# A change to a kernel

A Trainium2 kernel in raw Bass. Each change is traced through the code before it is run; then its result is given, and at the end why.

## The kernel

This version passes the check below. Parts that the changes do not touch are left out, as marked.

~~~python
from contextlib import ExitStack
import concourse.bass as bass
from concourse import mybir
F32 = mybir.dt.float32
BF16 = mybir.dt.bfloat16
I32 = mybir.dt.int32
ALU = mybir.AluOpType
ACT = mybir.ActivationFunctionType
AX = mybir.AxisListType
P = 128
LN_EPS = 1e-5
RMS_EPS = 1e-12
TINY = 1e-37
INF = 1e30
PAD_D2 = 1e35
def gated_stack(nc, x, ctx_in, g_xattn, g_ffn, gamma_x, gamma_slot, slot_embeds, w1, w2, Wc, bc,
                eW1, eb1, eW2, eb2, gate_w, gate_b, temperature, out):
    B, S, D = x.shape
    L = ctx_in.shape[1]
    LPB = P // B
    C = LPB - 1
    N = L // C
    R = N + 1
    STEPS = S + C - 1
    TT = B // 2
    SP = P // 2
    NS, NT, _ = slot_embeds.shape
    SLOTS = NS * NT
    KS = SLOTS // P
    HID = w1.shape[1]
    Q = HID // P
    E = eW1.shape[0]
    assert D == P and C * N == L and B * LPB == P and S <= SP
    LAST_KEY = 4 * L + 8
    assert LAST_KEY < 2 * 8192
    TG = 5
    GPB = C // TG
    NG = B * GPB
    HALVES = ((0, 8), (8, C))
    DG = 5
    DSPANS = [(0, 1), (1, DG)] + [(n, n + DG) for n in range(DG, STEPS, DG)]
    ND = len(DSPANS)
    SPANS = [(DG * n, DG * n + DG) for n in range(STEPS // DG - 1)] + [(STEPS - DG, STEPS - 2), (STEPS - 2, STEPS)]
    NSP = len(SPANS)
    SMALL_AT = 2
    EXIT = 8192.0
    TIE = 2.0 ** -60
    RING = 6
    KEYS_A = 14
    WARM_AT = 8
    KEYS_WARM, MASK_WARM, NORM_WARM = 20, 7, (1, 1, 6)
    TAIL_C = 4
    XT_BANKS = {2: (5, 6, 7, 0), 3: (0, 1, 2, 3), 4: (0, 1, 2, 3)}
    H_BANKS = (5, 6, 7, 4)
    LAST_BANKS = (3, 6, 7, 2)
    START_WARM = 10
    ACT_SQ = 5
    POOL_SQ = 8
    with ExitStack() as stack:
        def sb(name, shape, dt=F32):
            return stack.enter_context(nc.sbuf_tensor(name, shape, dt))
        def sem(name):
            return stack.enter_context(nc.semaphore(name))
        ctx_n = sb("ctx_n", [P, B * C, D])
        region_x = sb("region_x", [P, B * L])
        ctx_t = region_x[:, :].rearrange("p (g n) -> p g n", n=N)
        move_w = region_x[:, 0:STEPS * R // 2].bitcast(BF16).rearrange("p (s n) -> p s n", n=R)
        moves = region_x[:, STEPS * R // 2:STEPS * R // 2 + RING * DG * N].bitcast(BF16)\
            .rearrange("p (h r n) -> p h r n", h=2, r=RING * DG)
        up_r, side_r = moves[:, 0, :, :], moves[:, 1, :, :]
        ew1_s = region_x[:, 7072:7072 + E * HID].rearrange("p (e f) -> p e f", e=E)
        disp_e = region_x[:, 0:KS * B * SP].rearrange("p (k b s) -> p k b s", k=KS, b=B)
        comb_e = region_x[:, 2048:2048 + TT * SLOTS].rearrange("p (t n) -> p t n", t=TT)
        xw_s = region_x[:, 4096:4096 + TT * HID].rearrange("p (t f) -> p t f", t=TT)
        ht_s = region_x[:, 0:2 * Q * B * SP].rearrange("p (r q n) -> p r q n", r=2, q=Q)
        region_d = sb("region_d", [P, STEPS * P])
# ... lines 77 to 79 left out
        acc_t = region_d[:, 0:B * SP]
        part_t = region_d[:, 1024:1024 + 2 * B * SP].rearrange("p (r n) -> p r n", r=2)
        wt_b = region_d[:, 4096:4096 + E * B * S].rearrange("p (e n) -> p e n", e=E)
        wt_t = region_d[0:E, 512:512 + TT * P]
        disp_t = region_d[:, 0:TT * SLOTS].rearrange("p (t n) -> p t n", t=TT)
        comb_t = region_d[:, 2048:2048 + KS * B * SP].rearrange("p (k n) -> p k n", k=KS)
        NHR = 4
# ... lines 87 to 93 left out
        wt_rows = nc.dram_tensor("wt_rows", (E, B * S), F32).ap()
        x_s = sb("x_s", [P, TT, D])
# ... lines 96 to 107 left out
        ident = sb("ident", [P, P])
# ... lines 109 to 127 left out
        row4b = sb("row4b", [P, C])
        csum_g = sb("csum_g", [P, B, GPB])
        csum = sb("csum", [P, B])
        csum_b = sb("csum_b", [P, B, SP])
        gx_b = sb("gx_b", [P, 2])
        gf_b = sb("gf_b", [P, 2])
        tgx = sb("tgx", [P, 2])
        tgf = sb("tgf", [P, 2])
        tgr = sb("tgr", [P, TT])
        gam_x = sb("gam_x", [P, 1])
        gam_s = sb("gam_s", [P, 1])
        se_n = sb("se_n", [P, KS, D])
        se_sq = sb("se_sq", [P, KS])
        se_r = sb("se_r", [P, KS])
        se_t = sb("se_t", [P, SLOTS])
        w1_s = sb("w1_s", [P, HID])
        w2_s = sb("w2_s", [P, Q, D])
        wc_n = sb("wc_n", [P, 2, D])
        wc_t = sb("wc_t", [P, 2, D])
        bc_s = sb("bc_s", [1, D])
        b1_n = sb("b1_n", [E * Q, P])
        b1_t = sb("b1_t", [P, E * Q])
        b2_s = sb("b2_s", [E, D])
        gw_s = sb("gw_s", [P, E])
        gb_b = sb("gb_b", [P, E])
        temp_s = sb("temp_s", [P, 1])
        rtemp = sb("rtemp", [P, 1])
        d_max = sb("d_max", [P, KS, B])
        d_sum = sb("d_sum", [P, KS, B])
        d_inv = sb("d_inv", [P, KS, B])
        c_nmax = sb("c_nmax", [P, TT])
        c_sum = sb("c_sum", [P, TT])
        c_inv = sb("c_inv", [P, TT])
        gates = sb("gates", [P, TT, E])
        top = sb("top", [P, TT, 8])
        top_i = sb("top_i", [P, TT, 8], mybir.dt.uint32)
        top_f = sb("top_f", [P, TT, 2])
        e_iota = sb("e_iota", [P, E])
        gdiff = sb("gdiff", [P, TT])
        gexp = sb("gexp", [P, TT])
        gden = sb("gden", [P, TT])
        wgt = sb("wgt", [P, 2, TT])
        wt1 = sb("wt1", [P, TT, E])
        wt2 = sb("wt2", [P, TT, E])
        wt = sb("wt", [P, TT, E])
        ps = stack.enter_context(nc.psum_tensor("ps", [P, 8, 512], F32))
# ... lines 174 to 184 left out
        dve_c = sem("dve_c")
# ... lines 186 to 190 left out
        small_ps = sem("small_ps")
        small_up = sem("small_up")
# ... lines 193 to 228 left out
        lc_exp = sem("lc_exp")
        d_inv_up = sem("d_inv_up")
        disp_ps = sem("disp_ps")
        disp_up = sem("disp_up")
        comb_ps = sem("comb_ps")
        comb_up = sem("comb_up")
        h_ps = sem("h_ps")
        h_up = sem("h_up")
        z_up = sem("z_up")
        y_ps = sem("y_ps")
        y_up = sem("y_up")
        hy_used = sem("hy_used")
        f0_ps = sem("f0_ps")
        f0_used = sem("f0_used")
        xa_ps = sem("xa_ps")
        g_ps = sem("g_ps")
        gd_up = sem("gd_up")
        ge_up = sem("ge_up")
        wt_up = sem("wt_up")
        wtt_ps = sem("wtt_ps")
        wtt_up = sem("wtt_up")
        b2_ps = sem("b2_ps")
        eh_ps = sem("eh_ps")
        eh_up = sem("eh_up")
        eo_ps = sem("eo_ps")
        eo_up = sem("eo_up")
        fin_up = sem("fin_up")
        wt_in = [sem(f"wt_in{e}") for e in range(E)]
        wt_out = sem("wt_out")
        fin_ps = sem("fin_ps")
        pads2 = sem("pads2")
        aa_pool = sem("aa_pool")
        sq_up = sem("sq_up")
        aa_act = sem("aa_act")
        under_up = sem("under_up")
        acc_up = sem("acc_up")
        se_sum = sem("se_sum")
        se_root = sem("se_root")
        g_in = sem("g_in")
        se_in = sem("se_in")
        w12_in = sem("w12_in")
        relu_up = sem("relu_up")
        def bank(i):
            return ps[:, i, :]
        keys_b = bank(0)[:, 0:B * (S + 1)].rearrange("p (b s) -> p b s", b=B)
        keys_u = bank(6)[:, 0:B * (S + 1)].rearrange("p (b s) -> p b s", b=B)
        def tokens(ap):
            return ap.rearrange("p (b s) -> p b s", b=B)[:, :, 0:S]
        def lane(b, c):
            return LPB * b + 1 + c
        QUARTER = N // 32 * 32
        def ring(s):
            return s % (RING * DG)
        def spread(at, steps):
            return bank(at)[:, 0:steps * N].rearrange("p (s n) -> p s n", n=N)
        def diagonal(b, c0, c1, row0, row1):
            base = prod[row0:row1, c0, lane(b, c0):lane(b, c0) + 1]
            return bass.AP(tensor=base.tensor, offset=base.offset,
                           ap=[list(base.ap[0]), [P + 1, c1 - c0], [P, S]])
        SMALL_ALL = 16 * 9
        CONSTS = 6
        SIGN_LAG, EXIT_LAG, WEIGH_LAG = 4, 5, 6
        Z_BANKS, W_BANKS = (3, 4), (6, 7)
        def slot_tile(n):
            return n // (2 * KS), n % 2, n // 2 % KS
        block = stack.enter_context(nc.Block())
        @block.sync
        def _(sp):
            sp.wait_ge(zeroed, 1)
            for h in range(2):
                sp.dma_start(x_s[SP * h:SP * h + S, :, :],
                             x[h::2, :, :].rearrange("t s d -> s t d")).then_inc(x_in, 16)
            for b in range(B):
                src = ctx_in[b, :, :].rearrange("(c p) d -> p c d", p=N)
                size = C // len(ctx_part[b])
                for j, part in enumerate(ctx_part[b]):
                    for p0, p1 in ((0, 96), (96, N)):
                        sp.dma_start(ctx_n[p0:p1, C * b + size * j:C * b + size * (j + 1), :],
                                     src[p0:p1, size * j:size * (j + 1), :]).then_inc(part, 16)
                if b == 1:
                    sp.dma_start(se_n[:, :, :], slot_embeds.rearrange("e t d -> (e t) d").rearrange("(k p) d -> p k d", p=P))\
                       .then_inc(se_in, 16)
            sp.dma_start(w1_s[:, :], w1).then_inc(w12_in, 16)
            sp.dma_start(w2_s[:, :, :], w2.rearrange("(q p) d -> p q d", p=P)).then_inc(w12_in, 16)
            sp.dma_start(gx_b[:, :], g_xattn.unsqueeze(0).to_broadcast([P, 2])).then_inc(g_in, 16)
            sp.dma_start(gf_b[:, :], g_ffn.unsqueeze(0).to_broadcast([P, 2])).then_inc(g_in, 16)
            for dst, src in (
                (wc_n[:, :, :], Wc.rearrange("e (h d) -> e h d", h=2)),
                (b1_n[:, :], eb1.rearrange("e (q p) -> (e q) p", p=P)),
                (gam_x[:, :], gamma_x.unsqueeze(1)),
                (gam_s[:, :], gamma_slot.unsqueeze(1)),
                (bc_s[:, :], bc.unsqueeze(0)),
                (b2_s[:, :], eb2),
                (gw_s[:, :], gate_w),
                (gb_b[:, :], gate_b.unsqueeze(0).to_broadcast([P, E])),
                (temp_s[:, :], temperature.unsqueeze(0).to_broadcast([P, 1])),
            ):
                sp.dma_start(dst, src).then_inc(small_in, 16)
            sp.wait_ge(prod_ps, 2 * B)
            sp.dma_start(ew1_s, eW1.rearrange("e d f -> d e f")).then_inc(ew1_in, 16)
            sp.wait_ge(gap_up, STEPS)
            sp.wait_ge(u_up, STEPS)
            sp.dma_start(ew2_s, eW2.rearrange("e (q p) d -> p e q d", p=P)).then_inc(ew2_in, 16)
            sp.wait_ge(wtt_up, 1)
            sp.dma_start(wt_rows.rearrange("e (b s) -> e b s", b=B), tokens(wt_t[:, :])).then_inc(wt_out, 16)
            sp.wait_ge(wt_out, 16)
            for e in range(E):
                sp.dma_start(wt_b[:, e, :], wt_rows[e:e + 1, :].to_broadcast([P, B * S])).then_inc(wt_in[e], 16)
            for t in range(0, TT, 2):
                sp.wait_ge(fin_up, t + 2)
                for h in range(2):
                    sp.dma_start(out[2 * t + h:2 * t + 4:2, :, :].rearrange("t s d -> s t d"),
                                 x_s[SP * h:SP * h + S, t:t + 2, :]).then_inc(out_done, 16)
            sp.wait_ge(out_done, 16 * TT)
        @block.gpsimd
        def _(pool):
            g = nc.gpsimd
            g.memset(eps[:, :], LN_EPS).then_inc(consts, 1)
            g.memset(ident[:, :], 0.0).then_inc(consts, 1)
            g.memset(ones[:, :], 1.0).then_inc(consts, 1)
            pool.wait_ge(consts, 3)
            g.affine_select(out=ident[:, :], in_=ident[:, :], compare_op=ALU.not_equal, fill=1.0, base=0,
                            pattern=[[-1, P]], channel_multiplier=1).then_inc(consts, 1)
            g.iota(lane_i[:, :], pattern=[[0, 1]], base=0, channel_multiplier=1).then_inc(consts, 1)
            g.iota(key_row[:, :], pattern=[[4, N]], base=4 - 4 * N, channel_multiplier=0,
                   allow_small_or_imprecise_dtypes=True).then_inc(consts, 1)
            g.memset(prod[:, 0:C - 1, :], PAD_D2).then_inc(pads, 1)
            g.memset(prod[:, S:STEPS, :], PAD_D2).then_inc(pads, 1)
            g.memset(prod[:, C - 1:S, 0:P:LPB], PAD_D2).then_inc(pads, 1)
            g.memset(turn[:, :], 0.0).then_inc(pads, 1)
            g.memset(tiny[:, :], TINY).then_inc(pads2, 1)
            g.memset(lane_sel[:, :], 0.0).then_inc(pads, 1)
            pool.wait_ge(pads, 5)
            g.affine_select(out=turn[:, :], in_=turn[:, :], compare_op=ALU.not_equal, fill=1.0, base=0,
                            pattern=[[-1, N]], channel_multiplier=1).then_inc(pads, 1)
            pool.wait_ge(pads, 6)
            g.affine_select(out=turn[:, :], in_=turn[:, :], compare_op=ALU.not_equal, fill=1.0, base=-N,
                            pattern=[[0, N]], channel_multiplier=1).then_inc(pads, 1)
            g.affine_select(out=lane_sel[:, :], in_=lane_sel[:, :], compare_op=ALU.not_equal, fill=1.0,
                            base=-1, pattern=[[-LPB, B]], channel_multiplier=1).then_inc(pads2, 1)
            g.iota(nrow4[:, :], pattern=[[-4 * N, C]], base=-4, channel_multiplier=-4,
                   allow_small_or_imprecise_dtypes=True).then_inc(pads2, 1)
            g.iota(row4b[:, :], pattern=[[4 * N, C]], base=6, channel_multiplier=4,
                   allow_small_or_imprecise_dtypes=True).then_inc(pads2, 1)
            g.iota(e_iota[:, :], pattern=[[1, E]], base=0, channel_multiplier=0,
                   allow_small_or_imprecise_dtypes=True).then_inc(pads2, 1)
            for b in range(B):
                for part in ctx_part[b]:
                    pool.wait_ge(part, 32)
                if b >= 2:
                    pool.wait_ge(aa_pool, b - 1)
                if b >= 1:
                    pool.wait_ge(sq_up, b)
                rows = ctx_n[0:N, C * b + ACT_SQ:C * b + ACT_SQ + POOL_SQ, :]
                g.tensor_tensor(squares[0:N, b % 2, :, :], rows, rows, ALU.mult).then_inc(sq_up, 1)
            pool.wait_ge(prod_ps, 2 * B)
            g.memset(move_w[:, :, 0:1], 0.0).then_inc(own_side, 1)
            pool.wait_ge(dist_ps, ND)
            g.memset(mask[0:N, :, :, S:SP], 0.0).then_inc(pads2, 1)
            pool.wait_ge(exp_ps, 2 * TT)
            g.memset(disp_e[:, :, :, S:SP], 0.0).then_inc(pads2, 1)
            pool.wait_ge(hy_used, B * KS)
            pool.wait_ge(f0_used, TT)
            for dst in (acc_t, part_t[:, (E - 1) % 2, :]):
                g.memset(dst.rearrange("p (b s) -> p b s", b=B)[:, :, S:SP], 0.0).then_inc(pads2, 1)
        @block.scalar
        def _(act):
            a = nc.scalar
            def roots(n, h):
                pair = slice(2 * h, 2 * h + 2)
                act.wait_ge(var_up, 4 * (n - 1) + 2 * h + 2)
                if n == 2:
                    a.activation(vr[:, 0, pair], mv[:, pair, 1], ACT.Sqrt)
                a.activation(vr[:, 1, pair], mv[:, pair, 1], ACT.Sqrt, bias=eps[:, 0:1]).then_inc(root_up, 1)
            def tokens_out(n, t, scale=1.0):
                act.wait_ge(xt_ps, TT * (n - 1) + t + 1)
                a.activation(xt_s[:, t * P:(t + 1) * P], bank(XT_BANKS[n][t])[:, 0:P], ACT.Copy,
                             scale=scale).then_inc(xt_up, 1)
            act.wait_ge(consts, 4)
            for i, scale in enumerate((1.0, TIE, EXIT, -1.0)):
                a.activation(scaled_i[:, i, :], ident[:, :], ACT.Copy, scale=scale).then_inc(scaled_i_up, 1)
            roots(1, 0)
            roots(1, 1)
            nsq = [0]
            def context_out(k):
                act.wait_ge(ctx_ps, k + 1)
                a.activation(region_x[:, k * TG * N:(k + 1) * TG * N], bank(k % 3)[:, 0:TG * N], ACT.Copy,
                             accum_out=csum_g[:, k // GPB, k % GPB:k % GPB + 1]).then_inc(ctx_up, 1)
            def norms(b, chunks):
                for c in chunks:
                    if nsq[0] >= 2:
                        act.wait_ge(aa_act, nsq[0] - 1)
                    a.activation(junk_a[0:N, nsq[0] % 2, :], ctx_n[0:N, C * b + c, :], ACT.Square,
                                 accum_out=aa_n[0:N, lane(b, c):lane(b, c) + 1]).then_inc(aa_act, 1)
                    nsq[0] += 1
            for k in range(GPB):
                context_out(k)
            act.wait_ge(xt_ps, TT)
            a.activation(xt_s[:, :], bank(6), ACT.Copy, scale=-2.0).then_inc(xt_up, 1)
            a.activation(xsq_s[:, :], bank(6), ACT.Square).then_inc(xt_up, 1)
            norms(0, range(2))
            context_out(GPB)
            act.wait_ge(bb_ps, 1)
            a.activation(bb_s[:, :, :].rearrange("p b s -> p (b s)"), bank(6), ACT.Copy).then_inc(bb_up, 1)
            norms(0, range(2, ACT_SQ))
            norms(1, range(0, ACT_SQ, GPB))
# ... lines 435 to 440 left out
            for n in range(WEIGH_LAG + NSP):
# ... lines 442 to 451 left out
                if 0 <= n - SIGN_LAG < NSP:
                    m = n - SIGN_LAG
                    s0, s1 = SPANS[m]
                    act.wait_ge(gap_up, s1)
                    rows = side_r[:, ring(s0):ring(s0) + s1 - s0, :]
                    a.activation(rows, rows, ACT.Sign, bias=tiny[:, 0:1]).then_inc(sign_up, 1)
                if 0 <= n - EXIT_LAG < NSP:
                    m = n - EXIT_LAG
                    s0, s1 = SPANS[m]
                    act.wait_ge(exit_ps, m + 1)
                    a.activation(up_r[:, ring(s0):ring(s0) + s1 - s0, :], spread(Z_BANKS[m % 2], s1 - s0),
                                 ACT.Sign).then_inc(exit_up, 1)
                if 0 <= n - WEIGH_LAG < NSP:
                    m = n - WEIGH_LAG
                    s0, s1 = SPANS[m]
                    act.wait_ge(weigh_ps, m + 1)
                    a.activation(move_w[:, s0:s1, 1:R], spread(W_BANKS[m % 2], s1 - s0),
                                 ACT.Copy, bias=-EXIT).then_inc(weigh_up, 1)
                if n == SMALL_AT:
                    act.wait_ge(small_ps, 1)
                    a.activation(wc_t[:, :, :].rearrange("p h d -> p (h d)"), bank(7)[:, 0:2 * D], ACT.Copy).then_inc(small_up, 1)
                    a.activation(b1_t[:, :], bank(7)[:, 2 * D:2 * D + E * Q], ACT.Copy).then_inc(small_up, 1)
                    act.wait_ge(small_ps, 2)
                    a.activation(se_t[:, :], bank(5), ACT.Copy, scale=gam_s[:, 0:1]).then_inc(small_up, 1)
            act.wait_ge(keys_up, STEPS - KEYS_A + 1)
            for b in range(B):
                last = a.activation(keys_x[:, b, KEYS_A:S + 1], keys[:, KEYS_A:S + 1], ACT.Copy,
                                    scale=lane_sel[:, b:b + 1])
            last.then_inc(keys_a, 1)
            act.wait_ge(g_in, 32)
            a.activation(tgx[:, :], gx_b[:, :], ACT.Tanh).then_inc(tg_up, 1)
            a.activation(tgf[:, :], gf_b[:, :], ACT.Tanh).then_inc(tg_up, 1)
            act.wait_ge(pads2, 6)
            act.wait_ge(kb_ps, 1)
            for c in range(C):
                if c >= 2:
                    act.wait_ge(mask_up, c - 1)
                a.activation(under[0:N, c % 2, :, :], keys_u[0:N, :, 1:S + 1], ACT.Relu,
                             bias=nrow4[0:N, c:c + 1]).then_inc(under_up, 1)
            roots(2, 0)
            tokens_out(2, 0, gam_x[:, 0:1])
            tokens_out(2, 1, gam_x[:, 0:1])
            roots(2, 1)
            def xw_out(t):
                act.wait_ge(xw_ps, t + 1)
                a.activation(xw_s[:, t, :], bank(1 + t), ACT.Copy).then_inc(xw_up, 1)
            xw_out(0)
            xw_out(1)
# ... lines 500 to 510 left out
            for t in range(TT):
                act.wait_ge(disp_ps, t + 1)
                a.activation(disp_t[:, t, :], bank(XT_BANKS[2][t]), ACT.Copy).then_inc(disp_up, 1)
            act.wait_ge(d_inv_up, 1)
            for n in range(B * KS):
# ... lines 516 to 529 left out
            for n in range(E * Q):
# ... lines 531 to 537 left out
                a.activation(tokens(ht_s[:, e % 2, q, :]), bank(n % 3)[:, 0:B * S].rearrange("p (b s) -> p b s", b=B),
                             ACT.Gelu, bias=b1_t[:, n:n + 1]).then_inc(eh_up, 1)
        @block.tensor
        def _(pe):
            T = nc.tensor
            pe.wait_ge(consts, 4)
            def keep_warm(times, free_bank=7):
                for _ in range(times):
                    T.matmul(bank(free_bank)[:, 0:P], ones[:, :], ident[:, :], start=True, stop=True)
            def transpose_tokens(n, t):
                pe.wait_ge(xn_up, TT * (n - 1) + t + 1)
                to, at = (6, t * P) if n == 1 else (XT_BANKS[n][t], 0)
                T.transpose(bank(to)[:, at:at + P], xn_s[:, t, :], ident[:, :]).then_inc(xt_ps, 1)
            def query_norms():
                pe.wait_ge(xt_up, 2)
                T.matmul(bank(6), ones[:, :], xsq_s[:, :], start=True, stop=True).then_inc(bb_ps, 1)
            def transpose_ctx(k):
                pe.wait_ge(ctx_part[0][k] if k < GPB else ctx_part[k // GPB][0], 32)
                if k >= 3:
                    pe.wait_ge(ctx_up, k - 2)
                for i in range(TG):
                    last = T.transpose(bank(k % 3)[:, i * N:(i + 1) * N], ctx_n[0:N, TG * k + i, :],
                                       ident[0:N, 0:N])
                last.then_inc(ctx_ps, 1)
            def products(n):
                b, h = divmod(n, 2)
                c0, c1 = HALVES[h]
                pe.wait_ge(ctx_up, GPB * b + (c1 + TG - 1) // TG)
                if n >= 3:
                    pe.wait_ge(prod_up, n - 2)
                for c in range(c0, c1):
                    last = T.matmul(bank(3 + n % 3)[0:N, (c - c0) * S:(c - c0 + 1) * S], ctx_t[:, C * b + c, :],
                                    xt_s[:, SP * b:SP * b + S], start=True, stop=True)
                last.then_inc(prod_ps, 1)
            def weights_by_feature():
                pe.wait_ge(small_in, SMALL_ALL)
                for h in range(2):
                    T.transpose(bank(7)[:, h * D:(h + 1) * D], wc_n[:, h, :], ident[:, :])
                T.transpose(bank(7)[:, 2 * D:2 * D + E * Q], b1_n[:, :], ident[0:E * Q, 0:E * Q]).then_inc(small_ps, 1)
                pe.wait_ge(se_up, KS)
                pe.wait_ge(prod_up, 2 * B)
                for k in range(KS):
                    last = T.transpose(bank(5)[:, k * P:(k + 1) * P], se_n[:, k, :], ident[:, :])
                last.then_inc(small_ps, 1)
            keep_warm(START_WARM)
            for k in range(GPB):
                transpose_ctx(k)
            for t in range(TT):
                transpose_tokens(1, t)
            pe.wait_ge(xt_up, 1)
            for b in range(1, B):
                transpose_ctx(GPB * b)
                products(2 * b - 2)
                if b == 1:
                    query_norms()
                transpose_ctx(GPB * b + 1)
                products(2 * b - 1)
                transpose_ctx(GPB * b + 2)
            products(2 * B - 2)
            products(2 * B - 1)
            pe.wait_ge(prod_up, 2 * B)
            pe.wait_ge(pads, 7)
            def exits(m):
                s0, s1 = SPANS[m]
                at = slice(ring(s0), ring(s0) + s1 - s0)
                pe.wait_ge(sign_up, m + 1)
                pe.wait_ge(u_up, s1)
                if m >= 2:
                    pe.wait_ge(exit_up, m - 1)
                T.matmul(spread(Z_BANKS[m % 2], s1 - s0), scaled_i[:, 1, :], side_r[:, at, :], start=True, stop=False)
                T.matmul(spread(Z_BANKS[m % 2], s1 - s0), scaled_i[:, 0, :], up_r[:, at, :],
                         start=False, stop=True).then_inc(exit_ps, 1)
            def weighed(m):
                s0, s1 = SPANS[m]
                at = slice(ring(s0), ring(s0) + s1 - s0)
                if m == 0:
                    pe.wait_ge(small_up, 3)
                if m >= 2:
                    pe.wait_ge(weigh_up, m - 1)
                T.matmul(spread(W_BANKS[m % 2], s1 - s0), scaled_i[:, 3, :], side_r[:, at, :], start=True, stop=False)
                pe.wait_ge(exit_up, m + 1)
                T.matmul(spread(W_BANKS[m % 2], s1 - s0), scaled_i[:, 2, :], up_r[:, at, :],
                         start=False, stop=True).then_inc(weigh_ps, 1)
            pe.wait_ge(scaled_i_up, 4)
            for n in range(WEIGH_LAG + NSP):
                if n < ND:
# ... lines 624 to 626 left out
                    for s in range(s0, s1):
                        last = T.matmul(bank(n % 3)[:, (s - s0) * N:(s - s0 + 1) * N], prod[0:R, s, :], turn[0:R, :],
                                        start=True, stop=True)
                    last.then_inc(dist_ps, 1)
                if n == SMALL_AT:
                    weights_by_feature()
# ... lines 633 to 638 left out
            for dst in (keys_u, keys_b):
                T.matmul(dst[0:N, :, KEYS_A:S + 1], ones[:, 0:N], keys_x[:, :, KEYS_A:S + 1], start=True, stop=True)
            pe.wait_ge(small_up, 3)
            pe.wait_ge(keys_up, STEPS - WARM_AT)
            keep_warm(KEYS_WARM)
            pe.wait_ge(keys_z, 1)
            for dst in (keys_u, keys_b):
                T.matmul(dst[0:N, :, 0:KEYS_A], ones[:, 0:N], keys_x[:, :, 0:KEYS_A],
                         start=True, stop=True).then_inc(kb_ps, 1)
            keep_warm(MASK_WARM)
            def aligned(t, h, c):
                return T.matmul(ps[SP * h:SP * h + SP, 1 + t, 0:D], mask[0:N, c, 2 * t + h, :],
                                ctx_n[0:N, C * (2 * t + h) + c, :], start=(c == 0), stop=(c == C - 1))
# ... lines 652 to 657 left out
            for t in range(TT):
                for c in range(C - TAIL_C, C):
                    for h in range(2):
                        last = aligned(t, h, c)
                        if c == C - 1:
                            last.then_inc(exp_ps, 1)
            pe.wait_ge(w12_in, 32)
            def xw_product(t):
                pe.wait_ge(xt_up, 2 + t + 1)
                T.matmul(bank(1 + t), xt_s[:, t * P:(t + 1) * P], w1_s[:, :], start=True, stop=True).then_inc(xw_ps, 1)
            keep_warm(NORM_WARM[0])
            for h in range(2):
                transpose_tokens(2, 2 * h)
                transpose_tokens(2, 2 * h + 1)
                if h == 0:
                    xw_product(0)
                    xw_product(1)
            pe.wait_ge(small_up, 3)
            pe.wait_ge(xt_up, 2 + TT)
            for k in range(KS):
                T.matmul(bank(XT_BANKS[2][k])[:, 0:B * S], se_t[:, k * P:(k + 1) * P], tokens(xt_s[:, :]),
                         start=True, stop=True).then_inc(ld_ps, 1)
            xw_product(2)
            xw_product(3)
            for t in range(TT):
                pe.wait_ge(xw_up, t + 1)
                T.matmul(bank(1 + t), xt_s[:, t * P:(t + 1) * P], se_t[:, :], start=True, stop=True).then_inc(lc_ps, 1)
            pe.wait_ge(ld_exp, KS)
            pe.wait_ge(pads2, 7)
            for t in range(TT):
                for k in range(KS):
                    last = T.transpose(bank(XT_BANKS[2][t])[:, k * P:(k + 1) * P],
                                       disp_e[:, k, 2 * t:2 * t + 2, :].rearrange("p h s -> p (h s)"), ident[:, :])
                last.then_inc(disp_ps, 1)
            pe.wait_ge(lc_exp, TT)
            for k in range(KS):
                for t in range(TT):
                    last = T.transpose(bank(1 + k)[:, t * P:(t + 1) * P], comb_e[:, t, k * P:(k + 1) * P], ident[:, :])
                last.then_inc(comb_ps, 1)
            def hidden(n):
                t, h, k = slot_tile(n)
                if k == 0 and h == 0:
                    pe.wait_ge(disp_up, TT if n == 0 else t + 1)
                if n == 3:
                    pe.wait_ge(comb_up, KS)
                if n >= 4:
                    pe.wait_ge(h_up, n - 3)
                T.matmul(bank(H_BANKS[n % 4]), disp_t[SP * h:SP * h + S, t, k * P:(k + 1) * P],
                         xw_s[SP * h:SP * h + S, t, :], start=True, stop=True).then_inc(h_ps, 1)
            def combined(n):
                t, h, k = slot_tile(n)
                pe.wait_ge(h_up, n + 1)
                if k == 0 and h == 0:
                    pe.wait_ge(comb_up, KS)
                    if t >= 2:
                        pe.wait_ge(z_up, t - 1)
                at = SP * (2 * t + h)
                last = T.matmul(ps[SP * h:SP * h + SP, t % 2, :], comb_t[:, k, at:at + SP], h_s[:, n % NHR, :],
                                start=(k == 0), stop=(k == KS - 1))
                last.then_inc(hy_used, 1)
            pe.wait_ge(xw_up, TT)
            def by_hidden(t):
                pe.wait_ge(z_up, t + 1)
                if t >= 1:
                    pe.wait_ge(y_up, t)
                for q in range(Q):
                    last = T.transpose(bank(2)[:, q * P:(q + 1) * P], z_s[:, q * P:(q + 1) * P], ident[:, :])
                last.then_inc(y_ps, 1)
            def second_layer(t):
                pe.wait_ge(y_up, t + 1)
                if t >= 1:
                    pe.wait_ge(f0_used, t)
                for q in range(Q):
                    last = T.matmul(bank(3)[:, 0:D], y_t[:, q, t * P:(t + 1) * P], w2_s[:, q, :],
                                    start=(q == 0), stop=(q == Q - 1))
                last.then_inc(f0_ps, 1)
            for n in range(0, B * KS + 2, 2):
                if n < B * KS:
# ... lines 736 to 745 left out
            def mean_and_bias(t):
                dst = bank(4 + t)[:, 0:D]
                T.matmul(dst, csum_b[:, 2 * t:2 * t + 2, :].rearrange("p h s -> p (h s)"), wc_t[:, 1, :],
                         start=True, stop=False)
                T.matmul(dst, ones[0:1, :], bc_s[0:1, :], start=False, stop=False)
            def token_part(t):
                pe.wait_ge(xt_up, 2 + TT + t + 1)
                T.matmul(bank(4 + t)[:, 0:D], xt_s[:, t * P:(t + 1) * P], wc_t[:, 0, :],
                         start=False, stop=True).then_inc(xa_ps, 1)
            pe.wait_ge(small_up, 2)
            pe.wait_ge(csum_up, 1)
            mean_and_bias(0)
# ... lines 758 to 775 left out
            def expert_hidden(e):
                if e == 0:
                    pe.wait_ge(ew1_in, 16)
                for q in range(Q):
                    n = e * Q + q
                    if n >= 3:
                        pe.wait_ge(eh_up, n - 2)
                    T.matmul(bank(n % 3)[:, 0:B * S], ew1_s[:, e, q * P:(q + 1) * P], tokens(xt_s[:, :]),
                             start=True, stop=True).then_inc(eh_ps, 1)
            def expert_out(e):
                if e == 0:
                    pe.wait_ge(ew2_in, 16)
                if e >= 2:
                    pe.wait_ge(eo_up, e - 1)
                for q in range(Q):
                    pe.wait_ge(eh_up, Q * e + q + 1)
                    if e == E - 1 and q == Q - 1:
                        sums_turned()
                    last = T.matmul(bank(4 + e % 2)[:, 0:B * S], ew2_s[:, e, q, :], tokens(ht_s[:, e % 2, q, :]),
                                    start=(q == 0), stop=(q == Q - 1))
                last.then_inc(eo_ps, 1)
            def sums_turned():
                pe.wait_ge(pads2, 9)
                pe.wait_ge(acc_up, E)
                for t in range(TT):
                    T.matmul(bank(LAST_BANKS[t])[:, 0:D], acc_t[:, t * P:(t + 1) * P], ident[:, :],
                             start=True, stop=False)
            def last_turned():
                pe.wait_ge(pads2, 9)
                for t in range(TT):
                    pe.wait_ge(eo_up, E + t // 2)
                    T.matmul(bank(LAST_BANKS[t])[:, 0:D], part_t[:, (E - 1) % 2, t * P:(t + 1) * P], ident[:, :],
                             start=False, stop=True).then_inc(fin_ps, 1)
            def weights_by_expert():
                pe.wait_ge(wt_up, 1)
                for t in range(TT):
                    last = T.transpose(bank(7)[0:E, t * P:(t + 1) * P], wt[:, t, :], ident[:, :])
                last.then_inc(wtt_ps, 1)
            def second_biases():
                pe.wait_ge(wtt_up, 1)
                T.matmul(bank(3)[:, 0:B * S], b2_s[:, :], tokens(wt_t[:, :]), start=True, stop=True).then_inc(b2_ps, 1)
            def gate_logits():
                for t in range(TT):
                    dst = bank(6)[:, t * E:(t + 1) * E]
                    last = T.matmul(dst, xt_s[:, t * P:(t + 1) * P], gw_s[:, :], start=True, stop=True)
                last.then_inc(g_ps, 1)
            expert_hidden(0)
            gate_logits()
            for e in range(E):
                if e + 1 < E:
                    expert_hidden(e + 1)
                if e == 1:
                    weights_by_expert()
                expert_out(e)
                if e == 1:
                    second_biases()
            last_turned()
        @block.vector
        def _(dve):
            v = nc.vector
            done = [0]
            def link(ins):
                done[0] += 1
                ins.then_inc(dve_c, 1)
                dve.wait_ge(dve_c, done[0])
            def mark(ins):
                done[0] += 1
                ins.then_inc(dve_c, 1)
            def variances(h):
                pair = (2 * h, 2 * h + 1)
                dve.wait_ge(dve_c, done[0])
                for t in pair:
                    mark(v.bn_stats(stats[:, t, :], x_s[:, t, :]))
                dve.wait_ge(dve_c, done[0])
                for t in pair:
                    v.bn_aggr(mv[:, t, :], stats[:, t, :]).then_inc(var_up, 1)
            def normalise(n, h):
# ... lines 853 to 861 left out
                for t in (2 * h, 2 * h + 1):
                    v.tensor_scalar(xn_s[:, t, :], x_s[:, t, :], mv[:, t, 0:1], fac[:, t:t + 1],
                                    ALU.subtract, ALU.mult).then_inc(xn_up, 1)
            v.memset(x_s[:, :, :], 0.0).then_inc(zeroed, 1)
            dve.wait_ge(consts, CONSTS)
            link(v.tensor_scalar(lane_m[:, :], lane_i[:, :], LPB - 1, None, ALU.bitwise_and))
# ... lines 868 to 874 left out
            v.tensor_scalar(keys[:, STEPS:STEPS + 1], lane_f[:, :], 0.0, float(LAST_KEY),
                            ALU.is_gt, ALU.mult).then_inc(keys_up, 1)
            dve.wait_ge(x_in, 32)
            variances(0)
# ... lines 879 to 882 left out
            def square_sums(b):
                for part in ctx_part[b]:
                    dve.wait_ge(part, 32)
                for c in range(ACT_SQ + POOL_SQ, C):
                    if nsq[0] >= 2:
                        dve.wait_ge(aa_up, nsq[0] - 1)
                    v.tensor_tensor_reduce(junk_v[0:N, nsq[0] % 2, :], ctx_n[0:N, C * b + c, :],
                                           ctx_n[0:N, C * b + c, :], 1.0, 0.0, ALU.mult, ALU.add,
                                           aa_n[0:N, lane(b, c):lane(b, c) + 1]).then_inc(aa_up, 1)
                    nsq[0] += 1
            def store_products(b):
                dve.wait_ge(bb_rows, b + 1)
                dve.wait_ge(aa_act, ACT_SQ * (b + 1))
                dve.wait_ge(aa_up, (C - ACT_SQ - POOL_SQ) * (b + 1))
                dve.wait_ge(aa_pool, b + 1)
                for h, (c0, c1) in enumerate(HALVES):
                    n = 2 * b + h
                    dve.wait_ge(prod_ps, n + 1)
                    v.tensor_tensor(diagonal(b, c0, c1, 0, N),
                                    bank(3 + n % 3)[0:N, 0:(c1 - c0) * S].rearrange("p (c s) -> p c s", s=S),
                                    aa_n[0:N, lane(b, c0):lane(b, c1), None].to_broadcast([N, c1 - c0, S]),
                                    ALU.add).then_inc(prod_up, 1)
            def add_squares(b):
                dve.wait_ge(sq_up, b + 1)
                v.tensor_reduce(aa_n[0:N, lane(b, ACT_SQ):lane(b, ACT_SQ + POOL_SQ)], squares[0:N, b % 2, :, :],
                                AX.X, ALU.add).then_inc(aa_pool, 1)
            def norm_rows(b):
                if b == 0:
                    dve.wait_ge(bb_up, 1)
                    dve.wait_ge(pads, 5)
                v.tensor_copy(diagonal(b, 0, C, QUARTER, R),
                              bb_s[QUARTER:R, b:b + 1, 0:S].to_broadcast([R - QUARTER, C, S])).then_inc(bb_rows, 1)
            def slot_sums():
                dve.wait_ge(se_in, 16)
                for k in range(KS):
                    if k >= 2:
                        dve.wait_ge(dve_c, done[0] - 1)
                    mark(v.tensor_tensor_reduce(junk_v[:, k % 2, :], se_n[:, k, :], se_n[:, k, :], 1.0, 0.0,
                                                ALU.mult, ALU.add, se_sq[:, k:k + 1]))
                dve.wait_ge(dve_c, done[0])
                v.tensor_scalar(se_r[:, :], se_sq[:, :], 1.0 / D, None, ALU.mult).then_inc(se_sum, 1)
            def slots_normalised():
                dve.wait_ge(se_root, 1)
                link(v.tensor_scalar(se_r[:, :], se_r[:, :], RMS_EPS / D ** 0.5, None, ALU.max))
                link(v.reciprocal(se_r[:, :], se_r[:, :]))
                for k in range(KS):
                    v.tensor_scalar(se_n[:, k, :], se_n[:, k, :], se_r[:, k:k + 1], None, ALU.mult).then_inc(se_up, 1)
            square_sums(0)
            norm_rows(0)
# ... lines 932 to 943 left out
            def ring_free(s):
                for n in range(RING, NSP):
                    if s == SPANS[n][0]:
                        dve.wait_ge(weigh_ps, n - RING + 1)
            def side(s):
                v.tensor_tensor(side_r[:, ring(s), :], cost[:, s, 1:R], cost[:, s, 0:N],
                                ALU.subtract).then_inc(gap_up, 1)
            def above(s):
                v.tensor_tensor(up_r[:, ring(s), :], cost[:, s + 1, 0:N], m_s[:, s % 3, :],
                                ALU.subtract).then_inc(u_up, 1)
# ... lines 954 to 975 left out
            for s in range(STEPS - 1, -1, -1):
# ... lines 977 to 979 left out
                v.scalar_tensor_tensor(below[:, i % 2, 1:R], key4[:, :], keys[:, s + 1:s + 2], key4[:, :],
                                       ALU.is_lt, ALU.mult).then_inc(below_up, 1)
                for n in range(NSP):
                    if s == SPANS[n][1] - 1:
                        dve.wait_ge(weigh_up, n + 1)
                dve.wait_ge(below_up, i + 1)
                v.tensor_tensor_reduce(hit[:, i % 2, :], below[:, i % 2, :], move_w[:, s, :], 1.0, 0.0,
                                       ALU.add, ALU.max, keys[:, s:s + 1]).then_inc(keys_up, 1)
            dve.wait_ge(keys_up, STEPS + 1)
            v.tensor_tensor(keys_x[:, :, 0:KEYS_A], keys[:, None, 0:KEYS_A].to_broadcast([P, B, KEYS_A]),
                            lane_sel[:, :, None].to_broadcast([P, B, KEYS_A]), ALU.mult).then_inc(keys_z, 1)
            dve.wait_ge(pads2, 6)
            dve.wait_ge(kb_ps, 2)
            for c in range(C):
# ... lines 994 to 1015 left out
            for t in range(TT):
                dve.wait_ge(lc_ps, t + 1)
                v.tensor_reduce(c_nmax[:, t:t + 1], bank(1 + t), AX.X, ALU.max, negate=True).then_inc(lc_max, 1)
            for k in range(KS):
                dve.wait_ge(ld_exp, k + 1)
                mark(v.tensor_reduce(d_sum[:, k, :], disp_e[:, k, :, 0:S], AX.X, ALU.add))
            dve.wait_ge(dve_c, done[0])
            v.reciprocal(d_inv[:, :, :], d_sum[:, :, :]).then_inc(d_inv_up, 1)
            for k in range(KS):
# ... lines 1025 to 1029 left out
            def add_soft(t):
                dve.wait_ge(f0_ps, t + 1)
                v.scalar_tensor_tensor(x_s[:, t, :], bank(3)[:, 0:D], tgr[:, t:t + 1], x_s[:, t, :],
                                       ALU.mult, ALU.add).then_inc(f0_used, 1)
                dve.wait_ge(f0_used, t + 1)
            for t in range(TT):
# ... lines 1036 to 1060 left out
            link(v.tensor_scalar(gates[:, :, :], gates[:, :, :], rtemp[:, 0:1], None, ALU.mult))
            for t in range(TT):
                mark(v.max(top[:, t, :], gates[:, t, :]))
            dve.wait_ge(dve_c, done[0])
            v.tensor_tensor(gdiff[:, :], top[:, :, 1], top[:, :, 0], ALU.subtract).then_inc(gd_up, 1)
            for t in range(TT):
                mark(v.max_index(top_i[:, t, :], top[:, t, :], gates[:, t, :]))
            dve.wait_ge(dve_c, done[0])
            mark(v.tensor_copy(top_f[:, :, :], top_i[:, :, 0:2]))
            dve.wait_ge(ge_up, 1)
            link(v.tensor_scalar(gden[:, :], gexp[:, :], 1.0, None, ALU.add))
            link(v.reciprocal(wgt[:, 0, :], gden[:, :]))
            link(v.tensor_tensor(wgt[:, 1, :], wgt[:, 0, :], gexp[:, :], ALU.mult))
            for t in range(TT):
                for j, dst in ((0, wt1), (1, wt2)):
                    mark(v.tensor_scalar(dst[:, t, :], e_iota[:, :], top_f[:, t, j:j + 1], wgt[:, j, t:t + 1],
                                         ALU.is_equal, ALU.mult))
            dve.wait_ge(dve_c, done[0])
            v.tensor_tensor(wt[:, :, :], wt1[:, :, :], wt2[:, :, :], ALU.add).then_inc(wt_up, 1)
            dve.wait_ge(wtt_ps, 1)
            v.tensor_copy(wt_t[:, :], bank(7)[0:E, :]).then_inc(wtt_up, 1)
            def weigh_part(e, b0, b1):
                v.tensor_tensor(part_t[:, e % 2, :].rearrange("p (b s) -> p b s", b=B)[:, b0:b1, 0:S],
                                bank(4 + e % 2)[:, b0 * S:b1 * S].rearrange("p (b s) -> p b s", s=S),
                                wt_b[:, e, b0 * S:b1 * S].rearrange("p (b s) -> p b s", s=S),
                                ALU.mult).then_inc(eo_up, 1)
            dve.wait_ge(b2_ps, 1)
            v.tensor_copy(tokens(acc_t), bank(3)[:, 0:B * S].rearrange("p (b s) -> p b s", b=B)).then_inc(acc_up, 1)
            for e in range(E - 1):
                dve.wait_ge(eo_ps, e + 1)
                dve.wait_ge(wt_in[e], 16)
                if e >= 2:
                    dve.wait_ge(acc_up, e)
                weigh_part(e, 0, B)
                dve.wait_ge(eo_up, e + 1)
                dve.wait_ge(acc_up, e + 1)
                v.tensor_tensor(tokens(acc_t), tokens(acc_t), tokens(part_t[:, e % 2, :]), ALU.add).then_inc(acc_up, 1)
            dve.wait_ge(eo_ps, E)
            dve.wait_ge(wt_in[E - 1], 16)
            weigh_part(E - 1, 0, B // 2)
            weigh_part(E - 1, B // 2, B)
            for t in range(TT):
                dve.wait_ge(fin_ps, t + 1)
                v.scalar_tensor_tensor(x_s[:, t, :], bank(LAST_BANKS[t])[:, 0:D], tgf[:, 1:2], x_s[:, t, :],
                                       ALU.mult, ALU.add).then_inc(fin_up, 1)
_INS = ['x', 'ctx_1024', 'g_xattn', 'g_ffn', 'L0_ffn_gamma_x', 'L0_ffn_gamma_slot', 'L0_ffn_slot_embeds',
        'L0_ffn_w1', 'L0_ffn_w2', 'L1_xattn_W', 'L1_xattn_b', 'L1_ffn_W1', 'L1_ffn_b1', 'L1_ffn_W2', 'L1_ffn_b2',
        'L1_ffn_gate_w', 'L1_ffn_gate_b', 'L1_ffn_temperature']
def kernel(**inputs):
    import numpy as _np
    import concourse.bacc as _bacc
    from concourse import mybir as _mybir
    from concourse.bass_utils import run_bass_kernel_spmd as _run
    nc = _bacc.Bacc("TRN2", target_bir_lowering=False, num_devices=1)
    arrays, args = {}, []
    for name in _INS:
        a = _np.ascontiguousarray(inputs[name])
        if a.ndim == 0:
            a = a.reshape(1)
        arrays[f"in_{name}_dram"] = a
        args.append(nc.dram_tensor(f"in_{name}_dram", a.shape, _mybir.dt.from_np(a.dtype), kind="ExternalInput").ap())
    shape = inputs['x'].shape
    out = nc.dram_tensor("out_0_dram", tuple(shape), _mybir.dt.float32, kind="ExternalOutput").ap()
    gated_stack(nc, *args, out)
    r = _run(nc, [arrays], core_ids=[0])
    return r.results[0]["out_0_dram"]
~~~

## The check

Each version is built for the chip and then run in the instruction-level simulator with its race detector on. The run must end, and the outputs must be finite and agree with the reference within bounds. A version can fail by a data race, a semaphore race, a deadlock, NaN or inf, wrong values, a read of memory that it has not written, or a refusal by the build. The simulator fills memory that was never written with NaN and refuses most reads of bytes that still belong to an earlier tile.

## Change 1, to the kernel above

~~~diff
--- before.py
+++ after.py
@@ -52,7 +52,7 @@
     TAIL_C = 4
     XT_BANKS = {2: (5, 6, 7, 0), 3: (0, 1, 2, 3), 4: (0, 1, 2, 3)}
     H_BANKS = (5, 6, 7, 4)
-    LAST_BANKS = (3, 6, 7, 2)
+    LAST_BANKS = (6, 7, 0, 1)
     START_WARM = 10
     ACT_SQ = 5
     POOL_SQ = 8
@@ -146,7 +146,8 @@
         wc_t = sb("wc_t", [P, 2, D])
         bc_s = sb("bc_s", [1, D])
         b1_n = sb("b1_n", [E * Q, P])
-        b1_t = sb("b1_t", [P, E * Q])
+        b12_t = sb("b12_t", [P, E * Q + E])
+        b1_t, b2_t = b12_t[:, 0:E * Q], b12_t[:, E * Q:E * Q + E]
         b2_s = sb("b2_s", [E, D])
         gw_s = sb("gw_s", [P, E])
         gb_b = sb("gb_b", [P, E])
@@ -247,7 +248,7 @@
         wt_up = sem("wt_up")
         wtt_ps = sem("wtt_ps")
         wtt_up = sem("wtt_up")
-        b2_ps = sem("b2_ps")
+        sums_ps = sem("sums_ps")
         eh_ps = sem("eh_ps")
         eh_up = sem("eh_up")
         eo_ps = sem("eo_ps")
@@ -470,7 +471,7 @@
                 if n == SMALL_AT:
                     act.wait_ge(small_ps, 1)
                     a.activation(wc_t[:, :, :].rearrange("p h d -> p (h d)"), bank(7)[:, 0:2 * D], ACT.Copy).then_inc(small_up, 1)
-                    a.activation(b1_t[:, :], bank(7)[:, 2 * D:2 * D + E * Q], ACT.Copy).then_inc(small_up, 1)
+                    a.activation(b12_t[:, :], bank(7)[:, 2 * D:2 * D + E * Q + E], ACT.Copy).then_inc(small_up, 1)
                     act.wait_ge(small_ps, 2)
                     a.activation(se_t[:, :], bank(5), ACT.Copy, scale=gam_s[:, 0:1]).then_inc(small_up, 1)
             act.wait_ge(keys_up, STEPS - KEYS_A + 1)
@@ -573,7 +574,8 @@
                 pe.wait_ge(small_in, SMALL_ALL)
                 for h in range(2):
                     T.transpose(bank(7)[:, h * D:(h + 1) * D], wc_n[:, h, :], ident[:, :])
-                T.transpose(bank(7)[:, 2 * D:2 * D + E * Q], b1_n[:, :], ident[0:E * Q, 0:E * Q]).then_inc(small_ps, 1)
+                T.transpose(bank(7)[:, 2 * D:2 * D + E * Q], b1_n[:, :], ident[0:E * Q, 0:E * Q])
+                T.transpose(bank(7)[:, 2 * D + E * Q:2 * D + E * Q + E], b2_s[:, :], ident[0:E, 0:E]).then_inc(small_ps, 1)
                 pe.wait_ge(se_up, KS)
                 pe.wait_ge(prod_up, 2 * B)
                 for k in range(KS):
@@ -796,24 +798,20 @@
                 last.then_inc(eo_ps, 1)
             def sums_turned():
                 pe.wait_ge(pads2, 9)
-                pe.wait_ge(acc_up, E)
+                pe.wait_ge(acc_up, E - 2)
                 for t in range(TT):
-                    T.matmul(bank(LAST_BANKS[t])[:, 0:D], acc_t[:, t * P:(t + 1) * P], ident[:, :],
-                             start=True, stop=False)
+                    last = T.transpose(bank(3)[:, t * P:(t + 1) * P], acc_t[:, t * P:(t + 1) * P], ident[:, :])
+                last.then_inc(sums_ps, 1)
             def last_turned():
-                pe.wait_ge(pads2, 9)
                 for t in range(TT):
                     pe.wait_ge(eo_up, E + t // 2)
-                    T.matmul(bank(LAST_BANKS[t])[:, 0:D], part_t[:, (E - 1) % 2, t * P:(t + 1) * P], ident[:, :],
-                             start=False, stop=True).then_inc(fin_ps, 1)
+                    T.transpose(bank(LAST_BANKS[t])[:, 0:P],
+                                part_t[:, (E - 1) % 2, t * P:(t + 1) * P], ident[:, :]).then_inc(fin_ps, 1)
             def weights_by_expert():
                 pe.wait_ge(wt_up, 1)
                 for t in range(TT):
                     last = T.transpose(bank(7)[0:E, t * P:(t + 1) * P], wt[:, t, :], ident[:, :])
                 last.then_inc(wtt_ps, 1)
-            def second_biases():
-                pe.wait_ge(wtt_up, 1)
-                T.matmul(bank(3)[:, 0:B * S], b2_s[:, :], tokens(wt_t[:, :]), start=True, stop=True).then_inc(b2_ps, 1)
             def gate_logits():
                 for t in range(TT):
                     dst = bank(6)[:, t * E:(t + 1) * E]
@@ -827,8 +825,6 @@
                 if e == 1:
                     weights_by_expert()
                 expert_out(e)
-                if e == 1:
-                    second_biases()
             last_turned()
         @block.vector
         def _(dve):
@@ -1079,30 +1075,36 @@
             v.tensor_tensor(wt[:, :, :], wt1[:, :, :], wt2[:, :, :], ALU.add).then_inc(wt_up, 1)
             dve.wait_ge(wtt_ps, 1)
             v.tensor_copy(wt_t[:, :], bank(7)[0:E, :]).then_inc(wtt_up, 1)
-            def weigh_part(e, b0, b1):
-                v.tensor_tensor(part_t[:, e % 2, :].rearrange("p (b s) -> p b s", b=B)[:, b0:b1, 0:S],
-                                bank(4 + e % 2)[:, b0 * S:b1 * S].rearrange("p (b s) -> p b s", s=S),
-                                wt_b[:, e, b0 * S:b1 * S].rearrange("p (b s) -> p b s", s=S),
-                                ALU.mult).then_inc(eo_up, 1)
-            dve.wait_ge(b2_ps, 1)
-            v.tensor_copy(tokens(acc_t), bank(3)[:, 0:B * S].rearrange("p (b s) -> p b s", b=B)).then_inc(acc_up, 1)
+            def weigh_part(e, dst, b0, b1):
+                v.scalar_tensor_tensor(dst.rearrange("p (b s) -> p b s", b=B)[:, b0:b1, 0:S],
+                                       bank(4 + e % 2)[:, b0 * S:b1 * S].rearrange("p (b s) -> p b s", s=S),
+                                       b2_t[:, e:e + 1],
+                                       wt_b[:, e, b0 * S:b1 * S].rearrange("p (b s) -> p b s", s=S),
+                                       ALU.add, ALU.mult).then_inc(eo_up, 1)
+            dve.wait_ge(small_up, 2)
             for e in range(E - 1):
                 dve.wait_ge(eo_ps, e + 1)
                 dve.wait_ge(wt_in[e], 16)
-                if e >= 2:
-                    dve.wait_ge(acc_up, e)
-                weigh_part(e, 0, B)
-                dve.wait_ge(eo_up, e + 1)
-                dve.wait_ge(acc_up, e + 1)
-                v.tensor_tensor(tokens(acc_t), tokens(acc_t), tokens(part_t[:, e % 2, :]), ALU.add).then_inc(acc_up, 1)
+                if e >= 3:
+                    dve.wait_ge(acc_up, e - 2)
+                weigh_part(e, acc_t if e == 0 else part_t[:, e % 2, :], 0, B)
+                if e >= 1:
+                    dve.wait_ge(eo_up, e + 1)
+                    if e >= 2:
+                        dve.wait_ge(acc_up, e - 1)
+                    v.tensor_tensor(tokens(acc_t), tokens(acc_t), tokens(part_t[:, e % 2, :]), ALU.add).then_inc(acc_up, 1)
+            dve.wait_ge(sums_ps, 1)
+            x_all = x_s[:, :, :].rearrange("p t d -> p (t d)")
+            mark(v.scalar_tensor_tensor(x_all, bank(3), tgf[:, 1:2], x_all, ALU.mult, ALU.add))
             dve.wait_ge(eo_ps, E)
             dve.wait_ge(wt_in[E - 1], 16)
-            weigh_part(E - 1, 0, B // 2)
-            weigh_part(E - 1, B // 2, B)
+            weigh_part(E - 1, part_t[:, (E - 1) % 2, :], 0, B // 2)
+            weigh_part(E - 1, part_t[:, (E - 1) % 2, :], B // 2, B)
+            dve.wait_ge(dve_c, done[0])
             for t in range(TT):
                 dve.wait_ge(fin_ps, t + 1)
-                v.scalar_tensor_tensor(x_s[:, t, :], bank(LAST_BANKS[t])[:, 0:D], tgf[:, 1:2], x_s[:, t, :],
-                                       ALU.mult, ALU.add).then_inc(fin_up, 1)
+                v.scalar_tensor_tensor(x_s[:, t, :], bank(LAST_BANKS[t])[:, 0:D], tgf[:, 1:2],
+                                       x_s[:, t, :], ALU.mult, ALU.add).then_inc(fin_up, 1)
 _INS = ['x', 'ctx_1024', 'g_xattn', 'g_ffn', 'L0_ffn_gamma_x', 'L0_ffn_gamma_slot', 'L0_ffn_slot_embeds',
         'L0_ffn_w1', 'L0_ffn_w2', 'L1_xattn_W', 'L1_xattn_b', 'L1_ffn_W1', 'L1_ffn_b1', 'L1_ffn_W2', 'L1_ffn_b2',
         'L1_ffn_gate_w', 'L1_ffn_gate_b', 'L1_ffn_temperature']
~~~

### Trace

1. The hunks in diff order.
 - `LAST_BANKS` goes from (3, 6, 7, 2) to (6, 7, 0, 1).
 - `b1_t` becomes columns 0:E*Q of a new SBUF tensor `b12_t`, and `b2_t` becomes its last E columns.
 - Semaphore `b2_ps` is replaced by `sums_ps`.
 - ScalarE copies E*Q + E columns of bank 7 instead of E*Q.
 - PE adds a transpose of `b2_s` into bank 7, and `small_ps` moves onto it.
 - `sums_turned` waits `acc_up` E - 2, transposes `acc_t` into bank 3 and increments `sums_ps`.
 - `last_turned` becomes four transposes and loses its `pads2` wait.
 - `second_biases` and its call go, with PE's `wtt_up` wait.
 - On VectorE, `weigh_part` takes a destination and adds `b2_t`. The seed copy from bank 3 goes, the waits are renumbered, one add over all of `x_s` is inserted, and a `dve_c` wait stands before the final loop.

2. Sizes. The four-entry bank tuples give TT = 4, B = 8. `bank(5)` copied whole into `se_t` gives SLOTS = 512, KS = 4. `xw_s[:, t, :]` from a whole bank gives HID = 512, Q = 4. E is not printed. The max over `gates` writes 8 values, so E = 8 is used for the hand runs, and the index formulas are also kept in E.

3. Does the new transpose fit bank 7? Columns 0:256 hold `wc_t`, 256:288 hold b1 and 288:296 hold b2, which is below 512. The input `b2_s` is [8, 128], the identity [8, 8] and the output [128, 8], so the shapes agree. `b2_s` is among the nine loads, and `pe.wait_ge(small_in, SMALL_ALL)` with 144 covers it. The increment sits on the last of the four transposes. PE matmuls complete in program order, so `small_ps` 1 covers all of them. None accumulates, so clearing bits in the bank harms no data.

4. Is `b12_t` filled before it is read? ScalarE writes all 40 columns after `small_ps` 1, as the second `small_up` increment. VectorE has `dve.wait_ge(small_up, 2)` before the first `weigh_part`. The increments come from one FIFO engine in the order `wc_t`, `b12_t`, `se_t`, so value 2 means `b12_t` is done. Gelu still reads `b1_t[:, n:n+1]`, the same columns 0:32. `weighed(0)` waits `small_up` 3, so bank 7 is not reused before the wider copy.

5. Is the bias algebra the same? The old result was sum wt_e·o_e plus the matmul of `b2_s` and `wt_t`, that is sum wt_e·b2_e. The new instruction computes (bank + b2[:, e])·wt_b. Banks 4 and 5 have output features on partitions, and `b2_t[:, e:e+1]` is [128, 1] by feature. The terms match. The operands are one PSUM tensor, one SBUF tensor and one SBUF pointer scalar, which respects the limit of one PSUM tensor input. All of them start at partition 0.

6. The VectorE loop by hand.
 - e = 0: waits `eo_ps` 1 and `wt_in[0]`, writes `acc_t`, `eo_up` 1. No add.
 - e = 1: writes part 1, `eo_up` 2. The add waits `eo_up` 2, which covers both the `acc_t` seed and part 1. `acc_up` 1.
 - e = 2: part 0 has had no earlier use in this loop, so no wait is needed. The add waits `eo_up` 3 and `acc_up` 1. `acc_up` 2.
 - e = 3: part 1 was last read by add 1, and the wait is `acc_up` 1. The add waits `acc_up` 2.
 - e = 6: part 0 was read by add 4, wait `acc_up` 4. The add waits `eo_up` 7 and `acc_up` 5. `acc_up` becomes 6 = E - 2.

7. Does part 1 at e = 7 race with add 5, given that no `acc_up` wait stands there? `dve.wait_ge(sums_ps, 1)` precedes it. PE raises `sums_ps` only after `acc_up` 6, so add 5 is complete.

8. Does the earlier write to `acc_t` hit old contents? Columns 0:512 of `region_d` overlay `disp_t`, which `hidden` reads on PE. `eo_ps` 1 is raised by a later PE matmul, and matmuls finish in order. `wt_t` occupies 512:1024 and the parts 1024:2048, so the outgoing DMA of `wt_t` is untouched. Pool's pad memsets cover only S:SP columns, disjoint from the token columns. The lines defining some other views are left out.

9. Could `sums_turned` block? It runs in `expert_out(7)` at q = 3, after `eh_up` 32. It needs `acc_up` 6, which needs `eo_ps` 7 from `expert_out(6)`, already issued. VectorE then waits `sums_ps` before `eo_ps` 8, and PE needs nothing more from VectorE to finish expert 7: its `eo_up` wait there was 6, already reached. `last_turned` waits `eo_up` 8, 8, 9, 9, and VectorE reaches 7 + 2 = 9. No cycle exists here.

10. Bank 3: is it free? `second_layer` used it and VectorE read it before `f0_used`. The later token transpose into bank 3 was read by ScalarE, earlier in its FIFO than the gelus counted by `eh_up` 32. The four transposes fill columns 0:512, no further PE write touches bank 3, and the open group of expert 7 is in bank 5, outside that zero region.

11. Banks 0 and 1 in `last_turned`: the last hidden tiles are n = 28..31 in banks 1, 2, 0, 1. ScalarE's reads of n = 30 and 31 are done at `eh_up` 32, which `pe.wait_ge(eh_up, Q * e + q + 1)` demands before expert 7's last matmul. Banks 6 and 7 held gate logits and `wt` transposes. VectorE consumed both before its first `eo_up`, and PE sees `eo_up` 8. While VectorE weighs the second half it reads bank 5, and PE writes banks 6 and 7. No bank meets another engine.

12. Removed waits. PE's `wtt_up` wait guarded reading `wt_t`, and PE reads it no more. The `pads2` wait in `last_turned` is covered by the `pads2` 9 in `sums_turned`, earlier on the same queue. `pads2` counts tiny, lane_sel, nrow4, row4b, e_iota, mask, disp_e, then two: 9. The pads of `acc_t` and part 1 are therefore written before the full-width transposes, so no unwritten column is read.

13. The add into `x_all`: bank 3 is [128, 512], with token rows and column t*128 + d, and `x_s` flattened has the same order. In place with an identical pattern it reads and writes the same elements. `mark` counts it, and `dve.wait_ge(dve_c, done[0])` precedes the final loop's reads of `x_s`. Only after that does `fin_up` release the output DMAs. The final bank slices are [:, 0:128], matching D = P. The result is x + g·(experts 0..6) + g·(expert 7), the old value up to rounding. The last earlier writer of `x_s` is in left-out lines (partly left out: `normalise`), and no removed wait dealt with it.

14. Weighing. No fault is found. The riskiest new access is the overwrite of part 1 at e = 7 together with the two-stage update of `x_s`. `dve.wait_ge(sums_ps, 1)` closes the first and `dve.wait_ge(dve_c, done[0])` the second. The `acc_up` count of E - 2 matches the adds exactly. The forecast is that the version passes.

Verdict before the run: it passes the check (chance of passing: 91 in 100).

### Result

The version passed the check. It also gave the right result on a Trainium2 chip.

## Why change 1 passed

A near version failed with a data race:

~~~text
PsumBankConflict: PSUM bank conflict (core 0): DVE READ(ps) and the earlier PE WRITE(ps) both use PSUM bank 6, partitions 0-31, and nothing orders them: the earlier instruction is PE instruction #794 and engine DVE is only synchronized with PE instructions through #793.
Prior Instruction I-1937 :  PE Matmult wait:S[eo_up]>=8 out=[dt.float32@ps_set+3200:[[4096, 128], [1, 128]]] in=[dt.float32@ident_set:[[128, 128], [1, 128]], dt.float32@region_d_set+1664:[[8960, 128], [1, 128]]] start_tensor_calc=True stop_tensor_calc=True is_transpose=True tile_size=(128, 128) tile_position=(0, 0)  update:S[fin_ps]++1
[cut]
~~~

From that version to this one:

~~~diff
--- before.py
+++ after.py
@@ -53,5 +53,5 @@
     XT_BANKS = {2: (5, 6, 7, 0), 3: (0, 1, 2, 3), 4: (0, 1, 2, 3)}
     H_BANKS = (5, 6, 7, 4)
-    LAST_BANKS = (6, 7)
+    LAST_BANKS = (6, 7, 0, 1)
     START_WARM = 10
     ACT_SQ = 5
@@ -806,5 +806,5 @@
                 for t in range(TT):
                     pe.wait_ge(eo_up, E + t // 2)
-                    T.transpose(bank(LAST_BANKS[t // 2])[:, t % 2 * P:(t % 2 + 1) * P],
+                    T.transpose(bank(LAST_BANKS[t])[:, 0:P],
                                 part_t[:, (E - 1) % 2, t * P:(t + 1) * P], ident[:, :]).then_inc(fin_ps, 1)
             def weights_by_expert():
@@ -1104,5 +1104,5 @@
             for t in range(TT):
                 dve.wait_ge(fin_ps, t + 1)
-                v.scalar_tensor_tensor(x_s[:, t, :], bank(LAST_BANKS[t // 2])[:, t % 2 * P:t % 2 * P + D], tgf[:, 1:2],
+                v.scalar_tensor_tensor(x_s[:, t, :], bank(LAST_BANKS[t])[:, 0:D], tgf[:, 1:2],
                                        x_s[:, t, :], ALU.mult, ALU.add).then_inc(fin_up, 1)
 _INS = ['x', 'ctx_1024', 'g_xattn', 'g_ffn', 'L0_ffn_gamma_x', 'L0_ffn_gamma_slot', 'L0_ffn_slot_embeds',
~~~

The easiest place to break was the last loop, where VectorE reads one token tile while PE is still writing the next. VectorE passes `dve.wait_ge(fin_ps, t + 1)`, so it may read tile 0 once `fin_ps` is 1, with PE's transpose of tile 1 possibly in flight.

`LAST_BANKS = (6, 7, 0, 1)` with `bank(LAST_BANKS[t])[:, 0:P]` gives every tile its own bank, and the same wait orders each bank's write before its read.

The near version used `bank(LAST_BANKS[t // 2])`, which put tiles 0 and 1 in bank 6. Its message names PE I-1937, writing at `ps_set+3200`: 6 * 512 + 128, bank 6, column 128, so tile 1. The VectorE instruction is not named in the shown part; it is likely the final `scalar_tensor_tensor` for tile 0, ordered only through PE #793 while the write is #794. The columns are disjoint, yet the bank and partitions are shared.

The deciding rule stands in the message and in the Trainium skill's PSUM page: two engines must be ordered per bank and 32-partition quadrant, not per address. The kernel before the change also had four distinct banks, `(3, 6, 7, 2)`.

The trace in hindsight. The forecast was right. Steps 6, 7 and 9 decided most of it: six adds bring `acc_up` to E - 2 = 6, and `sums_ps` covers the overwrite of part 1.

Step 11 checked the banks' earlier owners and "reads bank 5, and PE writes banks 6 and 7", but never paired the final loop's read of tile t with PE's transpose of tile t + 1, the one pair that the near version broke.

E = 8 was a guess in step 2; the message's `S[eo_up]>=8` on tile 1 confirms it. Step 10 rested partly on left-out lines for bank 3's last token transpose, and step 11 for the reads of the gate logits in bank 6; the pass reports no conflict there.

To carry over. When PE outputs are released tile by tile with a counting semaphore and the bank assignment changes, check that the tile being read and each later tile that PE may already be writing lie in different PSUM banks or 32-partition quadrants, or that a wait orders that read and that write; disjoint columns of one bank are not enough.
